# A change to a kernel

A Trainium2 kernel in raw Bass. Each change is traced through the code before it is run; then its result is given, and at the end why.

## The inputs

From the reference program:

~~~python
kernel_name = 'mk_lm_tower_d1_tok_ids1024_r4_c0cdb6'
~~~

The reference program's inputs, by name, type and shape:

~~~text
x: int32 [4, 1024]
L0_tok_coeff_weight: float32 [50257, 4]
L0_tok_base_embed_weight: float32 [4, 256]
L0_tok_lang_bias: float32 [4, 256]
L0_attn_Wv: float32 [256, 256]
L0_attn_bv: float32 [256]
L0_attn_Wo: float32 [256, 256]
L0_attn_bo: float32 [256]
L0_ffn_moe_router: float32 [256, 8]
L0_ffn_moe_w13: float32 [8, 256, 1024]
L0_ffn_moe_w2: float32 [8, 512, 256]
~~~

## The kernel

This version passes the check below. Parts that the changes do not touch are left out, as marked.

~~~python
import math
from contextlib import ExitStack
import concourse.bass as bass
from concourse import mybir
F32 = mybir.dt.float32
BF16 = mybir.dt.bfloat16
F16 = mybir.dt.float16
I32 = mybir.dt.int32
U32 = mybir.dt.uint32
ALU = mybir.AluOpType
ACT = mybir.ActivationFunctionType
X = mybir.AxisListType.X
ds = bass.ds
P = 128
NBATCH, S, D = 4, 1024, 256
T = NBATCH * S
NT = T // P
KT = S // P
H = 16
DK = D // H
NB = 4
NA = NB + 1
E, FF = 8, 512
PART = 32
NSPLIT = 6
HG = H // 4
XR0 = 64
XC0 = XR0 + NA
XROWS = XC0 + NB
QROWS = XROWS + NA * NA
ONE_PAIR = 0x3F803F80
NJ = D // DK
# ... lines 33 to 36 left out
LEAD = 16
# ... lines 38 to 40 left out
XW = D + 2
DE = D + E
SLOTS = T // P
TROWS = 3 * P
# ... lines 45 to 58 stand in the diff
class Parts:
    pass
class Carve:
    def __init__(self, room):
        self.room, self.at = room, 0
    def __call__(self, name, shape, dt=F32):
        size = 2 if dt in (BF16, F16) else 4
        n = math.prod(shape[1:])
        words = -(-n * size // 4)
        view = self.room[0:shape[0], self.at:self.at + words]
        self.at += -(-words // 8) * 8
        assert self.at <= self.room.shape[1], (name, self.at, self.room.shape)
        if dt != F32:
            view = view.bitcast(dt)
        if n * size % 4:
            view = view[:, 0:n]
        if len(shape) > 2:
            names = "abcdef"[0:len(shape) - 1]
            view = view.rearrange(f"p ({' '.join(names)}) -> p {' '.join(names)}", **dict(zip(names[1:], shape[2:])))
        return view
class Chain:
    def __init__(self, eng, sem):
        self.eng, self.sem, self.n = eng, sem, 0
    def __call__(self, instruction):
        self.n += 1
        instruction.then_inc(self.sem, 1)
# ... lines 85 to 91 stand in the diff
    m5T, bv_s = early("m5T", [P, 2, NA]), early("bv_s", [P, 2])
    rep, kmov, m5_rows = early("rep", [P, 2, PART]), early("kmov", [P, 2, H, PART]), early("m5_rows", [P, 2, PART])
    k1, k2, kres = early("k1", [PART, H * PART], BF16), early("k2", [PART, H * PART], BF16), early("kres", [PART, H * PART])
# ... lines 95 to 103 left out
    z_c, xa = xtok[:, :, XC0:XROWS], xtok[:, :, XR0:XC0]
    pool_step = sem("a_pool_step")
    x_in, small_in, wv_in, later_in = sem("x_in"), sem("small_in"), sem("wv_in"), sem("later_in")
    const_ready, gathered = sem("const_ready"), [sem(f"gathered{b}") for b in range(NBATCH)]
    kr_ready, kq_in, kr_copied, kr_saved = sem("kr_ready"), sem("kq_in"), sem("kr_copied"), sem("kr_saved")
    dve_out, pe_step, va_zeroed, xq_set = sem("w_dve_out"), sem("w_pe_step"), sem("va_zeroed"), sem("xq_set")
    submax, exped, xtok_ready, va_ready = sem("submax"), sem("exped"), sem("xtok_ready"), sem("va_ready")
    ak_ready, xT_mm, xT_copied = sem("ak_ready"), sem("xT_mm"), sem("xT_copied")
    ak_mm, ak_copied, xq_copied = sem("ak_mm"), sem("ak_copied"), sem("xq_copied")
    own_mm, own_read, krb_ready = sem("own_mm"), sem("own_read"), sem("krb_ready")
    consts_ready, heads_in = sem("consts_ready"), sem("heads_in")
# ... lines 115 to 124 left out
    h1s, xn, rows = tmp("h1s", [P, 2, 2, DE]), tmp("xn", [P, 2, D]), tmp("rows", [P, 2, 2, XW], I32)
    rows_h, rows_f = rows[:].bitcast(F16), rows[:].bitcast(F32)
    top, top_i, top_f = tmp("top", [P, 2, 8]), tmp("top_i", [P, 2, 8], U32), tmp("top_f", [P, 2, 2])
    picked, chosen = tmp("picked", [P, 4, E]), tmp("chosen", [P, 2, E], BF16)
# ... lines 129 to 134 stand in the diff
    WB = 3
    count_i, tiles = tmp("count_i", [P, E], I32), tmp("tiles", [P, E])
    first = [tmp(f"first{i}", [P, E]) for i in range(4)]
# ... lines 138 to 141 left out
    slot_i, second_i = tmp("slot_i", [P, LCOLS], I32), tmp("second_i", [P, LCOLS], I32)
    te_f = qf[0:1].rearrange("p g q -> p (g q)").bitcast(F32)[:, 0:(E - 1) * LCOLS].rearrange("p (e t) -> p e t", e=E - 1)
    te_sum = tmp("te_sum", [1, LCOLS])
# ... lines 145 to 153 stand in the diff
    w_raw = tmp("w_raw", [P, WB, 2 * FF])
# ... lines 155 to 157 left out
    scores_ready, exp_done, summed = sem("scores_ready"), sem("exp_done"), sem("a_summed")
# ... lines 159 to 162 left out
    h_mm, h_copied, chosen_ready = sem("h_mm"), sem("h_copied"), sem("chosen_ready")
    rank_mm, rank_read, pos_ready = sem("rank_mm"), sem("rank_read"), sem("pos_ready")
# ... lines 165 to 167 left out
    w_in, w_hi, w_lo = [sem(f"w_in{k}") for k in range(WB)], sem("w_hi"), sem("w_lo")
    wo_in, blank_in, ex_in = sem("wo_in"), sem("blank_in"), sem("ex_in")
    router_mm, router_copied = sem("router_mm"), sem("router_copied")
    blk_ready, pair_mm, pair_copied = sem("blk_ready"), sem("pair_mm"), sem("pair_copied")
    near_ready, near_mm = sem("near_ready"), sem("near_mm")
    row_ready, table_in, table_copied, table_turned = sem("row_ready"), sem("table_in"), sem("table_copied"), sem("table_turned")
    scaled, halved, hot_ready = sem("scaled"), sem("halved"), sem("hot_ready")
    idx_ready, flags_ready, zeroed = sem("idx_ready"), sem("flags_ready"), sem("zeroed")
    kept, lead_row_ready, lead_in = sem("kept"), sem("lead_row_ready"), sem("lead_in")
    lead_copied, lead_turned, lead_ready = sem("lead_copied"), sem("lead_turned"), sem("lead_ready")
    hid_ready, y_copied = sem("hid_ready"), sem("y_copied")
    ACC, UB = 6, 7
    ROWB, NEARB = (0, 3), 3
    LAST = GROUPS - 1
    BC, BCT, PROD, M5T, KMOV, MMASK = range(1, 7)
    ZT, TRI, TOT = 256, 288, 288 + 2 * E
    pieces = []
    for e in range(E):
        for c in range(2):
            pieces.append((w13[e, P * c:P * c + P, :], g.w13_p[:, 0, c, e, :], g.w13_p[:, 1, c, e, :]))
# ... lines 188 to 199 stand in the diff
        return item // GITEMS, item % GITEMS // 8, item % 8 // 4, item % 4
# ... lines 201 to 206 stand in the diff
        out_rows = out[0:T].rearrange("(t p) d -> p t d", p=P)
        x_rows = g.xrows.rearrange("(t p) d -> p t d", p=P)
        def load(n):
            if n >= WB:
                sp.wait_ge(w_lo, n - WB + 1)
            sp.dma_start(raw(n), pieces[n][0]).then_inc(w_in[n % WB], 16)
        def store_h(grp):
            t = tile_of(grp, 0)
            sp.wait_ge(h_copied, 2 * grp + 2)
            sp.dma_start(out_rows[:, t:t + 2], h1s[:, grp % 2, :, 0:D]).then_inc(h_stored[grp % 2], 16)
        def store_x(grp):
            t = tile_of(grp, 0)
            sp.wait_ge(rows_ready, grp + 1)
            sp.dma_start(x_rows[:, t:t + 2], rows[:, grp % 2]).then_inc(x_stored[grp % 2], 16)
        def weights_and_keys():
# ... lines 222 to 231 left out
            sp.dma_start(g.woT_s[:, :, 0:D], ins["woT"].rearrange("(c p) e -> p c e", p=P)).then_inc(later_in, 16)
            sp.dma_start(wo_s, ins["wo"].rearrange("(c p) d -> p c d", p=P)).then_inc(wo_in, 16)
# ... lines 234 to 240 left out
            sp.dma_start(g.resid[XC0:XROWS, :], g.bt_ext[:]).then_inc(ex_in, 16)
        def heads_of_batches():
# ... lines 243 to 268 stand in the diff
                    sp.wait_ge(consts_ready, 1)
                for n in range(TROWS // P):
                    sp.dma_start(g.table[P * n:P * n + P, :], g.blank[:]).then_inc(blank_in, 16)
            if grp >= 1:
# ... lines 273 to 290 stand in the diff
                store_x(LAST)
            tiles_of.turn_x(sp, j % XBUF, j // XBUF + 1)
        if initial:
            sp.wait_ge(heads_in, 16 * (NBATCH - 1))
            sp.wait_ge(kr_saved, 16)
        for k in range(2):
            sp.wait_ge(h_stored[k], 16 * (GROUPS // 2))
            sp.wait_ge(x_stored[k], 16 * (GROUPS // 2))
    def tensor(pe):
        def query_product(grp, half):
# ... lines 301 to 303 left out
            if initial and half == 0 and grp == 1:
                pe.wait_ge(pair_copied, KT // 2)
# ... lines 306 to 310 left out
            pe.matmul(PS[:, UB, :], g.krb[:, b % 2, P * hg:P * hg + P],
                      g.xq[:, S * b + 512 * half:S * b + 512 * half + 512], start=True, stop=True).then_inc(u_mm, 1)
        def scores(u):
            if u >= BUFS:
                pe.wait_ge(exp_done, u - BUFS + 1)
            for i, item in enumerate(unit_items(u)):
                grp, kt, c, slot = place_of(item)
                if item % GITEMS in (0, 4):
                    pe.wait_ge(qf_ready, 2 * grp + 1 + c)
                if initial and item % (HG * GITEMS) == 0:
                    pe.wait_ge(ak_copied, grp // HG + 1)
# ... lines 322 to 325 left out
        def sums(quad):
            grp, kt, c, _ = place_of(4 * quad)
            if quad % GQUADS == 0 and grp >= 1:
                pe.wait_ge(acc_copied, grp)
            if initial and quad % (HG * GQUADS) == 0:
# ... lines 331 to 337 stand in the diff
        def fold(grp):
            pe.wait_ge(acc_copied, grp + 1)
# ... lines 340 to 345 stand in the diff
            batch = preparing(grp, 1)
            if batch is not None:
                pe.wait_ge(xT_copied, 2 * batch + 2)
# ... lines 349 to 361 left out
        def tile_rows(grp, kk):
# ... lines 363 to 371 left out
            else:
                pe.wait_ge(h_copied, 2 * grp + 1)
            pe.matmul(PS[:, UB, 0:DE], g.xT[0:XROWS, P * t:P * t + P], g.resid[:], start=True, stop=False)
            pe.matmul(PS[:, UB, 0:DE], z_blk[:, grp % 2, kk, :], g.pair[:, t % KT, :], start=False, stop=True).then_inc(h_mm, 1)
# ... lines 376 to 379 left out
        def last_rows():
            pe.wait_ge(z_placed, LAST + 1)
            for kk in range(2):
                t = tile_of(LAST, kk)
                pe.matmul(PS[:, ROWB[kk], 0:DE], z_blk[:, LAST % 2, kk, :], g.pair[:, t % KT, :], start=False, stop=True).then_inc(h_mm, 1)
        def slot_table():
# ... lines 386 to 388 left out
            pe.wait_ge(table_copied, 1)
# ... lines 390 to 403 stand in the diff
            tiles_of.wait_rows(pe, j + XBUF)
            tiles_of.down(pe, j % XBUF, j, now)
            tiles_of.up(pe, j % XBUF, j + XBUF, coming)
        def rank(grp):
            pe.wait_ge(chosen_ready, grp + 1)
            pe.wait_ge(u_read, min(2 * grp + 6, 2 * GROUPS))
            batch = preparing(grp + 1, 1)
            if batch is not None:
                pe.wait_ge(xT_copied, 2 * batch + 1)
# ... lines 413 to 505 left out
        def after(quad):
            grp, at = quad // GQUADS, quad % GQUADS
# ... lines 508 to 539 left out
            if at == ready and initial and grp == GROUPS - HG:
                pe.wait_ge(u_read, 2 * grp + 4)
# ... lines 542 to 548 stand in the diff
                turn_tokens(preparing(grp, 1), 1, UB)
            if at == 15 and preparing(grp, 2):
                pe.wait_ge(rank_read, grp)
# ... lines 552 to 556 left out
        if initial:
# ... lines 558 to 561 left out
            pe.wait_ge(kq_in, 16 * NA)
# ... lines 563 to 569 left out
        for u in range(UNITS):
# ... lines 571 to 575 left out
            while 4 * quad + 3 < WIDE * u and 4 * quad + 3 < ITEMS:
# ... lines 577 to 580 left out
                    after(quad)
# ... lines 582 to 588 stand in the diff
        lead_up(0)
        while quad < ITEMS // 4:
# ... lines 591 to 593 left out
        tiles_of.wait_rows(pe, 1)
# ... lines 595 to 597 left out
        tiles_of.wait_rows(pe, 2)
        lead_up(2)
        turn(LAST)
        tiles_of.wait_rows(pe, 3)
# ... lines 602 to 614 left out
    def gpsimd(pool):
        def low(n):
            pool.wait_ge(w_hi, n + 1)
            pool.tensor_tensor(pieces[n][2], raw(n), pieces[n][1], ALU.subtract).then_inc(w_lo, 1)
# ... lines 619 to 626 left out
        def lead_rows():
            for k in range(2):
                pool.wait_ge(noted[k], 64 * ((CUT + 2 - k) // 2))
            pool.wait_ge(lead_row_ready, 1)
# ... lines 631 to 636 stand in the diff
                pool.wait_ge(h_stored[k], 16 * ((CUT + 2 - k) // 2))
                pool.wait_ge(x_stored[k], 16 * ((CUT + 2 - k) // 2))
            for j in range(XBUF):
                tiles_of.gather(pool, j)
        def gather(batch):
            for t in range(KT * batch, KT * batch + KT):
                pool.indirect_dma_start(g.cw[:, t, :], None, ins["coeff"],
# ... lines 644 to 652 stand in the diff
            step(pool.memset(g.xT[0:XR0, 0:S], 0.0))
            step(pool.memset(own_head, 1.0))
            step(pool.affine_select(own_head, own_head, [[1, S]], ALU.is_ge, 0.0, 0, -NR))
            pool.affine_select(own_head, own_head, [[-1, S]], ALU.is_ge, 0.0, NR - 1, NR).then_inc(heads_ready, 1)
# ... lines 657 to 670 left out
            pool.sem_inc(consts_ready, 1)
# ... lines 672 to 688 left out
        for grp in range(GROUPS):
            if preparing(grp, 2) is not None:
# ... lines 691 to 711 stand in the diff
            pool.wait_ge(noted[k], 64 * ((GROUPS - k) // 2))
# ... lines 713 to 718 left out
        for k in range(2):
            pool.wait_ge(h_stored[k], 16 * (GROUPS // 2))
            pool.wait_ge(x_stored[k], 16 * (GROUPS // 2))
    def scalar(act):
        token_units = {(GITEMS * HG * (batch - 1) + 4 * 12) // WIDE: batch for batch in range(1, NBATCH)} if initial else {}
        gap_units = {(GITEMS * (grp + 2) + 4 * 9) // WIDE: grp for grp in range(GROUPS - 2)}
# ... lines 725 to 733 stand in the diff
        def first_tokens():
# ... lines 735 to 737 left out
            for half in range(2):
                act.wait_ge(xT_mm, half + 1)
                act.copy(g.xT[XR0:QROWS, 512 * half:512 * half + 512], PS[XR0:QROWS, half, :]).then_inc(xT_copied, 1)
# ... lines 741 to 744 left out
            act.copy(g.ak[:, 0:S], PS[:, 2, :].bitcast(BF16)).then_inc(ak_copied, 1)
        def last_rows():
# ... lines 747 to 751 left out
            act.copy(rows_h[:, LAST % 2, :, 0:D], xn[:]).then_inc(halved, 1)
        if initial:
            first_tokens()
        for u in range(UNITS):
            act.wait_ge(scores_ready, u + 1)
            if u >= RING:
                act.wait_ge(summed, (WIDE * (u - RING) + WIDE - 1) // 4 + 1)
            n, buf, at = len(unit_items(u)), WIDE * (u % BUFS), WIDE * (u % RING)
# ... lines 760 to 764 left out
                exponents(token_units[u])
# ... lines 766 to 778 stand in the diff
                gap_exp(LAST)
            tiles_of.copy_y(act, j % XBUF, j)
            tiles_of.silu(act, j % XBUF, j + XBUF)
    def vector(dve):
        link = Chain(dve, dve_step)
        def query_features(grp, half):
# ... lines 785 to 792 left out
            if half == 0 and grp >= 2:
                dve.wait_ge(scores_ready, (GITEMS * (grp - 1) - 1) // WIDE + 1)
# ... lines 795 to 816 left out
        def copy_rows(grp, kk):
            dve.wait_ge(h_mm, 2 * grp + kk + 1)
            if kk == 0 and grp >= 2:
                dve.wait_ge(h_stored[grp % 2], 16 * (grp // 2))
            dve.tensor_copy(h1s[:, grp % 2, kk, :], PS[:, ROWB[kk] if grp == LAST else UB, 0:DE]).then_inc(h_copied, 1)
        def choose(grp):
            logit = h1s[:, grp % 2, :, D:DE]
            dve.wait_ge(h_copied, 2 * grp + 2)
# ... lines 825 to 834 left out
        def normalise(grp):
            h = h1s[:, grp % 2, :, 0:D]
# ... lines 837 to 848 stand in the diff
                link(dve.scalar_tensor_tensor(t1[:], y[:], scale, y[:], ALU.mult, ALU.mult))
                link(dve.tensor_tensor(t1[:], t1[:], var[:], ALU.mult))
                link(dve.scalar_tensor_tensor(y[:], t1[:], -3.0, y[:], ALU.add, ALU.mult))
# ... lines 852 to 858 stand in the diff
            h = h1s[:, grp % 2, :, 0:D]
# ... lines 860 to 869 left out
        def last_slots():
# ... lines 871 to 876 left out
            for k in range(4):
                dve.tensor_scalar(row_hot[:, k, :], g.iota_r[:], at_row[:, k:k + 1], None, ALU.is_equal)
                hot = dve.tensor_scalar(tile_hot[:, k, :], g.iota_r[:, 0:LCOLS], at_tile[:, k:k + 1],
# ... lines 880 to 891 stand in the diff
            link(dve.tensor_copy(count_i[:], lead_gap[:]))
            link(dve.tensor_scalar(count_i[:], count_i[:], 7, None, ALU.logical_shift_right))
            link(dve.tensor_copy(full[:], count_i[:]))
            src = full
            for i, step in enumerate((1, 2, 4)):
                dve.tensor_copy(lead_at[i][:, 0:step], src[:, 0:step])
                link(dve.tensor_tensor(lead_at[i][:, step:], src[:, step:], src[:, 0:E - step], ALU.add))
                src = lead_at[i]
            link(dve.tensor_tensor(lead_at[3][:], src[:], full[:], ALU.subtract))
            dve.tensor_scalar(lead_at[0][:, 0:E - 1], lead_at[3][:, 1:E], g.row_no[:], None, ALU.is_le)
            dve.tensor_scalar(taken[:], lead_at[3][:], -1.0, float(LEAD), ALU.mult, ALU.add)
            link(dve.tensor_scalar(lead_gap[:, 0:E - 1], full[:, 0:E - 1], -1.0, float(SLOTS), ALU.mult, ALU.add))
# ... lines 904 to 909 stand in the diff
            link(dve.tensor_tensor(lead_te[:], g.iota_r[0:1, 0:LEAD].unsqueeze(1).to_broadcast([1, E - 1, LEAD]),
                                   lead_at[3][0:1, 1:E].unsqueeze(2).to_broadcast([1, E - 1, LEAD]), ALU.is_ge))
            link(dve.tensor_scalar(jump[:, 0:E - 1], jump[:, 0:E - 1], float(SLOTS), None, ALU.add))
            link(dve.tensor_reduce(lead_sum[:], lead_te[:].rearrange("p e t -> p t e"), X, ALU.add))
            dve.tensor_copy(g.tile_expert[:, 1:LEAD + 1], lead_sum[:])
        def lead_copy():
            dve.wait_ge(lead_in, 16)
            dve.tensor_copy(lead_f[:], lead_s[:]).then_inc(lead_copied, 1)
        def lead_slots():
            dve.wait_ge(lead_turned, 1)
            link(dve.tensor_tensor(lead_slot[:], PS[:, UB, 0:LEAD], g.spare_row[:, 0:LEAD], ALU.min))
            dve.tensor_scalar(g.idx_tok[:, 0:LEAD], lead_slot[:], 1, None, ALU.logical_shift_right).then_inc(lead_ready, 1)
            dve.tensor_scalar(lead_second[:], lead_slot[:], 1, None, ALU.bitwise_and).then_inc(lead_ready, 1)
            dve.wait_ge(lead_ready, 2)
            dve.tensor_copy(g.second[:, 0:LEAD], lead_second[:]).then_inc(lead_ready, 1)
# ... lines 925 to 1155 left out
        def router_out():
# ... lines 1157 to 1165 left out
            dve.tensor_copy(g.resid[0:H, :], PS[0:H, UB, 64:64 + DE]).then_inc(router_copied, 1)
# ... lines 1167 to 1182 left out
        if initial:
            dve.scalar_tensor_tensor(g.krb[0:PART, 1, :], k2[:], g.part_c[0:PART, 1:2], kres[:], ALU.mult, ALU.add)
# ... lines 1185 to 1190 stand in the diff
                own_top(preparing(grp - 1, 2), UB)
            if grp == (1 if initial else 0):
# ... lines 1193 to 1203 left out
            if grp >= 1:
# ... lines 1205 to 1216 stand in the diff
                tokens_normal(preparing(grp, 1))
# ... lines 1218 to 1231 left out
            if initial and grp == 0:
# ... lines 1233 to 1242 stand in the diff
            if preparing(grp, 0):
# ... lines 1244 to 1248 left out
            if initial and grp == GROUPS - HG:
# ... lines 1250 to 1257 stand in the diff
        lead_hidden(1)
        place_blocks(LAST)
# ... lines 1260 to 1286 left out
def row_maxima(g, sem, tmp):
    PS = g.PS
    xTr, xtile = tmp("xTr", [P, T]), tmp("xtile", [XROWS, 2, P])
    part, rest = tmp("rm_part", [H, 2, 512], BF16), tmp("rm_rest", [H, 2, 512])
    u_s, rmax = tmp("u_s", [P, HG, 4, P]), tmp("rmax", [P, NT, H])
    kr = tmp("rm_kr", [XC0, H * PART])
    kr_back, back = sem("rm_kr_back"), sem("rm_back")
    zeroed, replicated, u_mm, u_copied = sem("rm_zeroed"), sem("rm_replicated"), sem("rm_u_mm"), sem("rm_u_copied")
# ... lines 1295 to 1304 stand in the diff
        sp.dma_start(kr[XR0:XC0, :], g.kr_rows).then_inc(kr_back, 16)
        sp.wait_ge(replicated, 64)
        sp.wait_ge(kr_back, 16)
    def vector(dve):
        dve.sem_inc(u_copied, FREE)
        dve.sem_inc(maxed, FREE)
# ... lines 1311 to 1316 stand in the diff
                dve.wait_ge(u_mm, t + FREE)
                dve.tensor_copy(xtile[XR0:XC0, 0, :], g.xT[XR0:XC0, ds(t * P, P)]).then_inc(tile_in, 1)
                dve.wait_ge(u_mm, t + 1 + FREE)
                dve.wait_ge(scored, t * H + FREE)
# ... lines 1321 to 1324 left out
                for h in range(H):
                    dve.wait_ge(scored, t * H + h + 1 + FREE)
                    m = 2 + 2 * (h % 2)
                    dve.tensor_reduce(rmax[:, ds(t, 1), h], PS[:, m:m + 2, :].rearrange("p b k -> p (b k)").unsqueeze(1), X, ALU.max).then_inc(maxed, 1)
        dve.wait_ge(maxed, NT * H + FREE)
        dve.tensor_scalar(rmax[:], rmax[:], -1.0, None, ALU.mult).then_inc(negated, 1)
        link = Chain(dve, taken)
# ... lines 1332 to 1334 left out
        for n in range(8):
            dve.wait_ge(turned, n + 1)
            shift = PS[0:H, n, :]
            spread = g.xq[:, S * (n // 2):S * (n // 2) + S].rearrange("p (j r) -> p r j", j=NJ)[:, 32 * (n % 2):32 * (n % 2) + 32, :]
# ... lines 1339 to 1345 left out
    def tensor(pe):
# ... lines 1347 to 1350 left out
        with pe.Fori(0, NBATCH) as b:
            with pe.Fori(0, KT) as q:
                t = b * KT + q
                pe.wait_ge(tile_in, t + 1)
                pe.wait_ge(u_copied, t + FREE)
# ... lines 1356 to 1359 left out
                pe.wait_ge(u_copied, t + 1 + FREE)
                for h in range(H):
                    m = 2 + 2 * (h % 2)
                    pe.wait_ge(maxed, t * H + max(h - 1, 0) + FREE)
# ... lines 1364 to 1371 left out
            last.then_inc(turned, 1)
# ... lines 1373 to 1386 stand in the diff
    up_mm, sp_step = sem("up_mm"), sem("sp_step")
    silu_done, hid_ready, split_step, hid_split = sem("silu_done"), sem("hid_ready"), sem("split_step"), sem("hid_split")
# ... lines 1389 to 1398 left out
    def turn_x(sp, k, round_):
        sp.wait_ge(xs_in[k], 16 * round_ + 16)
        sp.sem_inc(sp_step, 1)
        sp.dma_start_transpose(xsT[:, k], xs[:, k, 0:4 * P]).then_inc(xT_in[k], 16)
    def turn_hidden(sp, k, j):
        sp.wait_ge(hid_split, j + 1)
        sp.sem_inc(sp_step, 1)
# ... lines 1406 to 1426 left out
    def lead_gather(pool, j):
        if j == XBUF:
            pool.sem_inc(y_free, XBUF + 1)
        next_gather(pool, j, 1)
# ... lines 1431 to 1533 left out
    def scalar(act):
        def body(i, last):
            for k in range(XBUF):
# ... lines 1537 to 1540 left out
                elif k == 0:
                    act.wait_ge(hid_turned, 1)
                    act.copy(hidT[XBUF - 1][:, 0:4, :], PS[:, HTB, :].rearrange("p (c r) -> p c r", c=4)).then_inc(hi_ready, 1)
        steps(act, body)
    def vector(dve):
        def body(i, last):
            for k in range(XBUF):
# ... lines 1548 to 1550 left out
                else:
                    dve.wait_ge(hi_ready, 1)
                    dve.tensor_tensor(hidT[k][:, 4:8, :], PS[:, HTB, :].rearrange("p (c r) -> p c r", c=4), hidT[k][:, 0:4, :],
# ... lines 1554 to 1559 stand in the diff
    return x
def tower(nc, ins, out):
    with ExitStack() as whole:
        def held(name, shape, dt=F32):
            return whole.enter_context(nc.sbuf_tensor(name, shape, dt))
        made = {}
        def sem(name):
            if name not in made:
                made[name] = whole.enter_context(nc.semaphore(name))
            return made[name]
        g = Parts()
        g.PS = whole.enter_context(nc.psum_tensor("PS", [P, 8, 512], F32))
        g.xrows = nc.dram_tensor("xrows", (T, XW), I32, kind="Internal").ap()
# ... lines 1573 to 1579 stand in the diff
        g.ident = held("ident", [P, P])
        g.identb = held("identb", [P, P], BF16)
# ... lines 1582 to 1588 left out
        g.part_r, g.part_c, g.row_no = held("part_r", [P, 1]), held("part_c", [P, 2]), held("row_no", [P, 1])
        g.flag, g.more, g.warm = held("flag", [1, 1], I32), held("more", [1, 1], I32), held("warm", [1, 1])
# ... lines 1591 to 1611 stand in the diff
        late = w13_room[:, E - 1:E].rearrange("p e f -> p (e f)")
# ... lines 1613 to 1621 left out
        sp_a, pool_a, dve_a, act_a, pe_a = attention(g, ins, out, sem, Carve(room[:]), Carve(early), Carve(late), True, x_a)
        used = [made[name] for name in made if name != "met" and name not in by_software and not name.startswith("gathered")]
        sp_r, dve_r, pe_r = row_maxima(g, sem, Carve(room[:]))
        x_b = experts(g, out, sem_again)
        sp_b, pool_b, dve_b, act_b, pe_b = attention(g, ins, out, sem_again, Carve(room[:]), Carve(early), Carve(late), False, x_b)
# ... lines 1627 to 1685 left out
~~~

## The check

Each version is built for the chip and then run in the instruction-level simulator with its race detector on. The run must end, and the outputs must be finite and agree with the reference within bounds. A version can fail by a data race, a semaphore race, a deadlock, NaN or inf, wrong values, a read of memory that it has not written, or a refusal by the build. The simulator fills memory that was never written with NaN and refuses most reads of bytes that still belong to an earlier tile.

## Change 1, to the kernel above

~~~diff
--- before.py
+++ after.py
@@ -45,14 +45,15 @@
 FREE = 2
 XBUF = 4
 WIDE, BUFS, RING = 3, 2, 4
-EARLY = 3
+EARLY = 5
 GROUPS = NBATCH * HG
 GITEMS = 4 * 2 * KT
 GQUADS = GITEMS // 4
 ITEMS = GROUPS * GITEMS
 UNITS = -(-ITEMS // WIDE)
-CUT = GROUPS - 3
+CUT = GROUPS - 4
 KEPT = NBATCH - 1
+VALUES = 8 + T // P * PART
 EPS = 1e-5
 ROOM = 11000
 TINY = 1e-30
@@ -85,7 +86,7 @@
         self.eng.wait_ge(self.sem, self.n)
 def attention(g, ins, out, sem, tmp, early, late, initial, tiles_of):
     PS, w13, w2 = g.PS, ins["w13"], ins["w2"]
-    wo_s = g.shared[:, EARLY * 4 * D + RING * WIDE * 512:].rearrange("p (c d) -> p c d", c=2)
+    wo_s = g.wo_s.rearrange("p (c d) -> p c d", c=2)
     base_s, lb_s, cst_s = early("base_s", [NB, D]), early("lb_s", [NB, D]), early("cst_s", [NB, D])
     bt, bc, msum = g.bt_ext[:, 0:D], early("bc", [NB, D]), early("msum", [NB, 2])
     wvT_s, bc_bc = early("wvT_s", [P, 2, D]), early("bc_bc", [P, 2, NB, NB])
@@ -129,6 +130,7 @@
     run = tmp("run", [P, 2, 2, E])
     place, prod = tmp("place", [P, 2, E]), tmp("prod", [P, 2, 2 * E])
     pos, pos_i = tmp("pos", [P, 4]), tmp("pos_i", [P, 2, 4], I32)
+    moments = tmp("moments", [P, 2, 2])
     stats, var, seed = tmp("stats", [P, 2, 6]), tmp("var_h", [P, 2]), tmp("seed", [P, 2], I32)
     mean, spread, y, t1 = tmp("mean", [P, 2]), tmp("spread", [P, 2]), tmp("y", [P, 2]), tmp("t1_h", [P, 2])
     rstd, gap, even = tmp("rstd_h", [P, 2]), tmp("gap", [P, 2, 2, 2]), tmp("even", [P, 2])
@@ -145,9 +147,9 @@
     full, taken, lead_gap = tmp("full", [P, E]), tmp("taken", [P, E]), tmp("lead_gap", [P, E])
     lead_at = [tmp(f"lead_at{i}", [P, E]) for i in range(4)]
     jump, row_from, late_at = tmp("jump", [P, E]), tmp("row_from", [P, 1]), tmp("late_at", [P, E])
-    by_wo = Carve(g.shared[:, EARLY * 4 * D + RING * WIDE * 512:])
-    lead_row, lead_s, lead_f = tmp("lead_row", [P, 1], I32), by_wo("lead_s", [LEAD, P], I32), by_wo("lead_f", [LEAD, P])
-    lead_te, lead_sum = by_wo("lead_te", [1, E - 1, LEAD]), by_wo("lead_sum", [1, LEAD])
+    by_lead = Carve(tiles_of.lead_room)
+    lead_row, lead_s, lead_f = tmp("lead_row", [P, 1], I32), by_lead("lead_s", [LEAD, P], I32), by_lead("lead_f", [LEAD, P])
+    lead_te, lead_sum = by_lead("lead_te", [1, E - 1, LEAD]), by_lead("lead_sum", [1, LEAD])
     lead_slot, lead_second = tmp("lead_slot", [P, LEAD], I32), tmp("lead_second", [P, LEAD], I32)
     late_no, at_tile = tmp("late_no", [P, 2, 2]), tmp("at_tile", [P, 4])
     at_row, at_row_i = tmp("at_row", [P, 4]), tmp("at_row_i", [P, 4], I32)
@@ -188,12 +190,18 @@
     for e in range(E):
         pieces.append((w2[e].rearrange("(c p) d -> p c d", p=P), g.w2_p[:, 0, :, e, :], g.w2_p[:, 1, :, e, :]))
     W13 = 2 * E
-    BESIDE = W13 + EARLY
+    pieces = pieces[0:W13 - 2] + pieces[W13:W13 + EARLY] + pieces[W13 - 2:W13] + pieces[W13 + EARLY:]
+    SPLIT = W13 - 2 + EARLY
+    BEFORE = GROUPS - HG
     def raw(n):
         piece = w_raw[:, n % WB, :]
-        return piece if n < W13 else piece.rearrange("p (c d) -> p c d", c=4)
+        return piece if len(pieces[n][1].shape) == 2 else piece.rearrange("p (c d) -> p c d", c=4)
     def pieces_of(grp):
-        return range(BESIDE * grp // GROUPS, BESIDE * (grp + 1) // GROUPS)
+        if grp < BEFORE:
+            return range(SPLIT * grp // BEFORE, SPLIT * (grp + 1) // BEFORE)
+        rest, left = len(pieces) - SPLIT, HG - 1
+        at = grp - BEFORE
+        return range(SPLIT + rest * min(at, left) // left, SPLIT + rest * min(at + 1, left) // left)
     def unit_items(u):
         return range(WIDE * u, min(WIDE * u + WIDE, ITEMS))
     def place_of(item):
@@ -201,6 +209,9 @@
     def preparing(grp, step):
         batch = grp // HG + 1
         return batch if initial and grp % HG == step and batch < NBATCH else None
+    def value_rows(t, c):
+        at = 8 + PART * t - 8 * c
+        return g.va[:, at:at + PART]
     def tile_of(grp, kk):
         return KT * (grp // HG) + 2 * (grp % HG) + kk
     def sync(sp):
@@ -243,26 +254,24 @@
             sp.wait_ge(heads_ready, 1)
             for b in range(1, NBATCH):
                 sp.dma_start(g.xT[0:XR0, S * b:S * b + S], g.xT[0:XR0, 0:S]).then_inc(heads_in, 16)
-        def keep_keys():
+        def keep_batches():
             sp.wait_ge(ak_copied, KEPT)
             sp.wait_ge(xq_copied, KEPT)
+            sp.wait_ge(xT_copied, 2 * KEPT)
+            sp.wait_ge(heads_in, 16 * (NBATCH - 1))
             sp.dma_start(g.kept_ak, g.ak[:, 0:S * KEPT]).then_inc(kept, 16)
             sp.dma_start(g.kept_xq, g.xq[:, 0:S * KEPT]).then_inc(kept, 16)
-        def keep_tokens():
-            sp.wait_ge(va_ready, KEPT)
-            sp.wait_ge(xT_copied, 2 * KEPT)
-            sp.wait_ge(heads_in, 16 * (NBATCH - 1))
-            sp.dma_start(g.kept_va, g.va[:, 0:KT * KEPT].rearrange("p t c r -> p (t c r)")).then_inc(kept, 16)
             sp.dma_start(g.kept_xT, g.xT[0:XROWS, 0:S * KEPT]).then_inc(kept, 16)
         if initial:
             weights_and_keys()
         for grp in range(GROUPS):
             for n in pieces_of(grp):
                 load(n)
-            if initial and grp == CUT - 1:
-                keep_keys()
-            if initial and grp == CUT:
-                keep_tokens()
+            if initial and grp == CUT - 2:
+                keep_batches()
+            if grp == LAST:
+                for j in range(XBUF):
+                    tiles_of.turn_x(sp, j, 0)
             if grp == 0:
                 if initial:
                     heads_of_batches()
@@ -273,18 +282,10 @@
                 store_h(grp - 1)
             if grp >= 2:
                 store_x(grp - 2)
-        for n in range(BESIDE, BESIDE + WB):
-            load(n)
-        for j in range(XBUF):
-            tiles_of.turn_x(sp, j, 0)
-        later = iter(range(BESIDE + WB, len(pieces)))
         for j in range(LEAD - XBUF):
             tiles_of.turn_hidden(sp, j % XBUF, j)
             if j == 0:
                 store_x(LAST - 1)
-            for n in later:
-                load(n)
-                break
             if j == 3:
                 store_h(LAST)
             if j == 7:
@@ -331,7 +332,7 @@
                 pe.wait_ge(va_ready, grp // HG + 1)
             pe.wait_ge(exp_done, (4 * quad + 3) // WIDE + 1)
             for slot in range(4):
-                last = pe.matmul(PS[32 * slot:32 * slot + 32, ACC, :], g.va[:, KT * (grp // HG) + kt, c, :],
+                last = pe.matmul(PS[32 * slot:32 * slot + 32, ACC, :], value_rows(KT * (grp // HG) + kt, c),
                                  prob[:, (4 * quad + slot) % (RING * WIDE), :],
                                  start=kt == 0 and c == 0, stop=kt == KT - 1 and c == 1)
             last.then_inc(summed, 1)
@@ -340,6 +341,8 @@
             pe.wait_ge(u_read, min(2 * grp + 4, 2 * GROUPS))
             if grp >= 1:
                 pe.wait_ge(rank_read, grp)
+            if grp == LAST - 1:
+                pe.wait_ge(lead_ready, 1)
             if initial and grp == 0:
                 pe.wait_ge(consts_ready, 1)
                 pe.wait_ge(pair_copied, KT)
@@ -390,14 +393,12 @@
             pe.matmul(PS[:, 0, 0:LCOLS], table_f[:], g.ident[:, 0:LCOLS], start=False, stop=True).then_inc(table_turned, 1)
         def lead_table():
             pe.wait_ge(lead_copied, 1)
-            pe.wait_ge(rank_read, LAST)
+            pe.wait_ge(rank_read, LAST - 1)
             pe.matmul(PS[:, UB, 0:LEAD], lead_f[:], g.ident[0:LEAD, 0:LEAD], start=True, stop=True).then_inc(lead_turned, 1)
         def lead_up(j):
             tiles_of.up(pe, j % XBUF, j, tiles_of.expert(pe, j))
         def lead_step(j):
             now, coming = tiles_of.expert(pe, j), tiles_of.expert(pe, j + XBUF)
-            if j == 0:
-                pe.wait_ge(w_lo, len(pieces))
             if j == 1:
                 pe.wait_ge(rank_read, GROUPS)
             tiles_of.wait_hidden(pe, j)
@@ -542,7 +543,7 @@
                 worst_own()
             if at == (10 if grp == LAST else 14) and grp >= 1:
                 rank(grp - 1)
-            if at == 11 and grp == LAST:
+            if at == 0 and grp == LAST:
                 lead_table()
             if at == 15 and preparing(grp, 1):
                 pe.wait_ge(rank_read, grp)
@@ -582,7 +583,7 @@
                 quad += 1
         if waiting is not None:
             after(waiting)
-        pe.wait_ge(w_lo, W13)
+        pe.wait_ge(w_lo, len(pieces))
         pe.wait_ge(lead_ready, 3)
         pe.wait_ge(exp_done, UNITS - 2)
         tiles_of.wait_rows(pe, 0)
@@ -631,6 +632,7 @@
             pool.indirect_dma_start(lead_s[:], None, g.table,
                                     bass.IndirectOffsetOnAxis(lead_row[0:LEAD].bitcast(U32), 0),
                                     bounds_check=TROWS - 1, oob_is_err=True).then_inc(lead_in, 16)
+        def first_rows():
             pool.wait_ge(zeroed, 1)
             pool.wait_ge(lead_ready, 1)
             for k in range(2):
@@ -644,9 +646,8 @@
                                         bass.IndirectOffsetOnAxis(g.xi[:, t:t + 1].bitcast(U32), 0)).then_inc(gathered[batch], 16)
         def values(batch):
             pool.wait_ge(xtok_ready, batch + 1)
-            for c in range(2):
-                last = pool.tensor_copy(g.va[:, KT * batch:KT * batch + KT, c, 8 * c:8 * c + NA], xa)
-            last.then_inc(va_ready, 1)
+            rows_of = g.va[:, 8:VALUES].rearrange("p (t r) -> p t r", r=PART)
+            pool.tensor_copy(rows_of[:, KT * batch:KT * batch + KT, 0:NA], xa).then_inc(va_ready, 1)
         def constants():
             step = Chain(pool, pool_step)
             own_head = g.xT[0:H, 0:S]
@@ -691,21 +692,23 @@
                 values(preparing(grp, 2))
             if initial and grp == GROUPS - HG:
                 pool.wait_ge(krb_ready, NBATCH)
+            if initial and grp == 1:
+                pool.wait_ge(pair_copied, KT)
+            if grp == BEFORE + 1:
+                pool.wait_ge(h_copied, 2 * BEFORE)
+                if initial:
+                    pool.wait_ge(kept, 48)
+            if grp == CUT + 2:
+                lead_rows()
             for n in pieces_of(grp):
                 pool.wait_ge(w_in[n % WB], 16 * (n // WB + 1))
                 pool.tensor_copy(pieces[n][1], raw(n)).then_inc(w_hi, 1)
                 low(n)
-            if grp == LAST:
-                lead_rows()
+            if grp == CUT + 2:
+                first_rows()
             if grp >= 1:
                 note(grp - 1)
-        for n in range(BESIDE, len(pieces)):
-            low(n)
-            if n == BESIDE:
-                tiles_of.lead_gather(pool, XBUF)
-            if n == BESIDE + 2:
-                tiles_of.lead_gather(pool, XBUF + 1)
-        for j in range(XBUF + 2, 2 * XBUF):
+        for j in range(XBUF, 2 * XBUF):
             tiles_of.lead_gather(pool, j)
         pool.wait_ge(row_ready, 1)
         for k in range(2):
@@ -725,9 +728,6 @@
         def gap_exp(grp):
             act.wait_ge(gap_ready, grp + 1)
             act.activation(gap[:, grp % 2, 1, :], gap[:, grp % 2, 0, :], ACT.Exp).then_inc(gap_done, 1)
-        def high(n):
-            act.wait_ge(w_in[n % WB], 16 * (n // WB + 1))
-            act.copy(pieces[n][1], raw(n)).then_inc(w_hi, 1)
         def exponents(batch):
             act.wait_ge(submax, batch + 1)
             act.activation(g.cw[:, KT * batch:KT * batch + KT], g.cw[:, KT * batch:KT * batch + KT], ACT.Exp).then_inc(exped, 1)
@@ -766,13 +766,9 @@
         gap_exp(GROUPS - 2)
         act.activation(g.warm[0:1, 0:1], g.ident[0:1, 0:1], ACT.Silu)
         act.sem_inc(y_copied, FREE)
-        act.wait_ge(summed, ITEMS // 4)
-        act.wait_ge(w_hi, BESIDE)
+        act.wait_ge(summed, ITEMS // 4 - 1)
         for j in range(XBUF):
-            high(BESIDE + j)
             tiles_of.silu(act, j, j)
-        for n in range(BESIDE + XBUF, len(pieces)):
-            high(n)
         for j in range(LEAD - XBUF):
             if j == 2:
                 last_rows()
@@ -837,12 +833,10 @@
             for kk in range(2):
                 last = dve.bn_stats(stats[:, kk, :], h[:, kk, :])
             link(last)
-            dve.tensor_tensor(mean[:], stats[:, :, 1], stats[:, :, 4], ALU.add)
-            dve.tensor_tensor(var[:], stats[:, :, 2], stats[:, :, 5], ALU.add)
-            link(dve.tensor_tensor(spread[:], stats[:, :, 1], stats[:, :, 4], ALU.subtract))
-            link(dve.tensor_tensor(spread[:], spread[:], spread[:], ALU.mult))
-            link(dve.tensor_scalar(spread[:], spread[:], 0.25, EPS, ALU.mult, ALU.add))
-            link(dve.scalar_tensor_tensor(var[:], var[:], 1.0 / D, spread[:], ALU.mult, ALU.add))
+            for kk in range(2):
+                last = dve.bn_aggr(moments[:, kk, :], stats[:, kk, :])
+            link(last)
+            link(dve.tensor_scalar(var[:], moments[:, :, 1], EPS, None, ALU.add))
             link(dve.tensor_scalar(seed[:], var[:].bitcast(I32), 1, None, ALU.logical_shift_right))
             link(dve.tensor_scalar(y[:].bitcast(I32), seed[:], -1.0, 1597463007.0, ALU.mult, ALU.add))
             for scale in (1.0, 0.25, 0.0625):
@@ -852,7 +846,7 @@
             dve.tensor_tensor(spread[:], top[:, :, 1], top[:, :, 0], ALU.subtract)
             link(dve.tensor_scalar(rstd[:], y[:], -0.125, None, ALU.mult))
             dve.tensor_tensor(gap[:, grp % 2, 0, :], spread[:], rstd[:], ALU.mult).then_inc(gap_ready, 1)
-            link(dve.scalar_tensor_tensor(mean[:], mean[:], -0.5, rstd[:], ALU.mult, ALU.mult))
+            link(dve.scalar_tensor_tensor(mean[:], moments[:, :, 0], -1.0, rstd[:], ALU.mult, ALU.mult))
             if grp == LAST:
                 dve.sem_inc(scaled, 1)
         def normal_rows(grp):
@@ -880,12 +874,13 @@
                                         late_no[:, k // 2, k % 2:k % 2 + 1], ALU.is_equal, ALU.mult)
             hot.then_inc(hot_ready, 1)
         def rows_cleared():
+            if initial:
+                dve.wait_ge(kept, 48)
+            dve.memset(tiles_of.rows, 0.0).then_inc(zeroed, 1)
+            dve.sem_inc(hid_ready, FREE)
+        def late_numbers():
             t = tile_of(LAST, 0)
             dve.tensor_scalar(late_no[:], g.pair_no[:, t:t + 2, :].rearrange("p t k -> p k t"), float(-4 * T), None, ALU.add)
-            if initial:
-                dve.wait_ge(kept, 64)
-            dve.memset(tiles_of.rows, 0.0).then_inc(zeroed, 1)
-            dve.sem_inc(hid_ready, FREE)
         def lead_tiles():
             count = run[:, (CUT + 1) % 2, 0, :]
             link(dve.tensor_tensor(lead_gap[:], count, g.expert_base[:], ALU.subtract))
@@ -904,6 +899,7 @@
             link(dve.tensor_tensor(lead_gap[:, 0:E - 1], lead_gap[:, 0:E - 1], lead_at[0][:, 0:E - 1], ALU.mult))
             link(dve.reduce_sum(lead_gap[:, E - 1:E], lead_gap[:, 0:E - 1], X))
             dve.tensor_tensor(lead_row[:], lead_gap[:, E - 1:E], g.row_no[:], ALU.add).then_inc(lead_row_ready, 1)
+        def lead_counts():
             link(dve.scalar_tensor_tensor(taken[:], taken[:], 0.0, full[:], ALU.max, ALU.min))
             dve.tensor_tensor(jump[:, 0:E - 1], taken[:, 1:E], taken[:, 0:E - 1], ALU.subtract)
             dve.tensor_tensor(row_from[:], g.row_no[:], taken[:, 0:1], ALU.add)
@@ -1185,6 +1181,8 @@
             dve.memset(g.resid[:], 0.0)
             pairs_first()
         for grp in range(GROUPS):
+            if grp == LAST:
+                lead_slots()
             if preparing(grp - 1, 1):
                 tokens_out(preparing(grp - 1, 1), 1)
             if preparing(grp - 1, 2):
@@ -1205,12 +1203,10 @@
                 place_blocks(grp - 1)
             if grp >= 2:
                 places_out(grp - 2)
-            if grp == LAST:
-                lead_tiles()
             if grp >= 1:
                 copy_rows(grp - 1, 0)
-            if grp == LAST:
-                rows_cleared()
+            if grp == CUT + 2:
+                lead_tiles()
             if preparing(grp, 0):
                 tokens_shifted(preparing(grp, 0))
             if preparing(grp, 1):
@@ -1233,10 +1229,10 @@
                 pairs_last()
             if grp >= 2:
                 weigh(grp - 2)
+            if grp == CUT + 2:
+                rows_cleared()
             if grp == LAST:
-                lead_copy()
                 rank_read_out(grp - 1)
-                lead_slots()
                 places_out(grp - 1)
                 normalise(grp - 1)
                 normal_rows(grp - 1)
@@ -1250,8 +1246,12 @@
                 flag_out()
             if 1 <= grp < LAST:
                 rank_read_out(grp - 1)
+            if grp == CUT + 2:
+                lead_copy()
             dve.wait_ge(summed, GQUADS * (grp + 1))
             dve.tensor_scalar(acc_s[:], PS[:, ACC, :], TINY, None, ALU.add).then_inc(acc_copied, 1)
+        lead_counts()
+        late_numbers()
         lead_hidden(0)
         weigh(LAST - 1)
         fold_out(LAST)
@@ -1295,10 +1295,9 @@
     tile_in, scored, maxed, negated = sem("rm_tile_in"), sem("rm_scored"), sem("rm_maxed"), sem("rm_negated")
     turned, taken = sem("rm_turned"), sem("rm_taken")
     def sync(sp):
-        for there, here in ((g.ak[:, 0:S * KEPT], g.kept_ak), (g.xq[:, 0:S * KEPT], g.kept_xq), (g.xT[0:XROWS, 0:S * KEPT], g.kept_xT),
-                            (g.va[:, 0:KT * KEPT].rearrange("p t c r -> p (t c r)"), g.kept_va)):
+        for there, here in ((g.ak[:, 0:S * KEPT], g.kept_ak), (g.xq[:, 0:S * KEPT], g.kept_xq), (g.xT[0:XROWS, 0:S * KEPT], g.kept_xT)):
             sp.dma_start(there, here).then_inc(back, 16)
-        sp.wait_ge(back, 64)
+        sp.wait_ge(back, 48)
         sp.wait_ge(zeroed, 2)
         for k in range(4):
             sp.dma_start(xTr[32 * k:32 * k + NA, :], g.xT[XR0:XC0, 0:T]).then_inc(replicated, 16)
@@ -1311,6 +1310,7 @@
         dve.memset(xTr[:], 0.0).then_inc(zeroed, 1)
         dve.memset(u_s[:], 0.0).then_inc(zeroed, 1)
         dve.wait_ge(zeroed, 2)
+        dve.wait_ge(back, 48)
         with dve.Fori(0, NBATCH) as b:
             with dve.Fori(0, KT) as q:
                 t = b * KT + q
@@ -1373,14 +1373,15 @@
     return sync, vector, tensor
 def experts(g, out, sem):
     PS = g.PS
-    tail = Carve(g.shared[:, E * 4 * D:])
     by_keys, by_queries = Carve(g.ak[:, 0:S * KEPT].bitcast(F32)), Carve(g.xq[:, 0:S * KEPT].bitcast(F32))
-    by_tokens, by_values = Carve(g.xT_room[:, 0:S * KEPT]), Carve(g.va[:, 0:KT * KEPT].rearrange("p t c r -> p (t c r)"))
+    by_units = Carve(g.ring)
     xs_w, xsT = by_queries("xs", [P, XBUF, XW], I32), by_keys("xsT", [P, XBUF, 4, P], F16)
     xs, rows = xs_w[:].bitcast(F16), by_queries.room[:, 0:XBUF * XW]
-    hid, act_s = tail("hid", [P, FF]), by_keys("act_s", [P, FF])
-    halves, y_s = by_tokens("halves", [P, XBUF, 2, FF], BF16), by_tokens("y_s", [P, XBUF, D])
-    hidT = [by_values(f"hidT{k}", [P, 8, P], BF16) for k in range(XBUF - 1)] + [tail("hidT3", [P, 8, P], BF16)]
+    hidT = [by_units(f"hidT{k}", [P, 8, P], BF16) for k in range(3)] + [by_keys("hidT3", [P, 8, P], BF16)]
+    halves = by_units("halves", [P, XBUF, 2, FF], BF16)
+    hid, act_s = by_units("hid", [P, FF]), by_units("act_s", [P, FF])
+    y_s = by_units("y_s", [P, XBUF, D])
+    lead_room = by_queries("lead", [P, 400])
     weight = by_queries("weight", [P, 2])
     xs_in, hT_in = [sem(f"xs_in{k}") for k in range(XBUF)], [sem(f"hT_in{k}") for k in range(XBUF)]
     y_out = [sem("y_out0"), sem("y_out1")]
@@ -1554,6 +1555,7 @@
                                       ALU.subtract).then_inc(lo_ready, 1)
         steps(dve, body)
     x = Parts()
+    x.lead_room = lead_room
     x.rows, x.turn_x, x.turn_hidden, x.gather, x.lead_gather = rows, turn_x, turn_hidden, gather, lead_gather
     x.expert, x.wait_rows, x.wait_hidden, x.up, x.down, x.silu, x.copy_y, x.hidden, x.halved = expert, wait_rows, wait_hidden, up, down, silu, copy_y, hidden, halved
     x.sync, x.gpsimd, x.vector, x.scalar, x.tensor = sync, gpsimd, vector, scalar, tensor
@@ -1573,7 +1575,6 @@
         g.kr_rows = nc.dram_tensor("kr_rows", (NA, H * PART), F32, kind="Internal").ap()
         g.kept_ak = nc.dram_tensor("kept_ak", (P, S * KEPT), BF16, kind="Internal").ap()
         g.kept_xq = nc.dram_tensor("kept_xq", (P, S * KEPT), BF16, kind="Internal").ap()
-        g.kept_va = nc.dram_tensor("kept_va", (P, KT * KEPT * 2 * PART), F32, kind="Internal").ap()
         g.kept_xT = nc.dram_tensor("kept_xT", (XROWS, S * KEPT), F32, kind="Internal").ap()
         g.slots = nc.dram_tensor("slots", (TROWS * P, 1), I32, kind="Internal").ap()
         g.table = g.slots.rearrange("(a b) o -> a (b o)", b=P)
@@ -1591,21 +1592,23 @@
         g.idx_tok, g.second = held("idx_tok", [P, ECOLS], I32), held("second", [P, ECOLS])
         g.tile_expert = held("tile_expert", [1, ECOLS + 1], I32)
         g.iota_e = g.iota_r[:, 0:E]
-        g.shared = held("shared", [P, EARLY * 4 * D + RING * WIDE * 512 + 2 * D])
-        g.ring = g.shared[:, EARLY * 4 * D:EARLY * 4 * D + RING * WIDE * 512]
+        shared = held("shared", [P, (EARLY - 1) * 4 * D + 2 * D + 2 * DE + T])
+        apiece = Carve(shared[:])
+        apiece("w2_first", [P, (EARLY - 1) * 4 * D])
+        g.wo_s, g.woT_s, g.xT_room = apiece("wo_s", [P, 2 * D]), apiece("woT_s", [P, 2, DE]), apiece("xT", [P, T])
+        g.ring = held("ring", [P, RING * WIDE * 512])
         g.pair, g.resid = held("pair", [P, KT, DE]), held("resid", [XROWS, DE])
-        g.xT_room = held("xT", [P, T])
         g.xT = g.xT_room[0:QROWS]
-        g.woT_s, g.bt_ext, g.bcT = held("woT_s", [P, 2, DE]), held("bt_ext", [NB, DE]), held("bcT", [P, 2, NB])
+        g.bt_ext, g.bcT = held("bt_ext", [NB, DE]), held("bcT", [P, 2, NB])
         g.rt_s, g.bo_col, g.bo_s = held("rt_s", [P, 2, E]), held("bo_col_s", [P, 2]), held("bo_s", [1, D])
         g.m_rep, g.j_mask = held("m_rep", [P, H, NA]), held("j_mask", [P, 2, NJ])
         g.krb, g.pat, g.xq = held("krb", [P, 2, H * PART], BF16), held("pat", [H, H * PART], BF16), held("xq", [P, T], BF16)
         g.ak = held("ak", [P, T], BF16)
-        g.va = held("va", [P, NT, 2, PART])
+        g.va = held("va", [P, VALUES])
         g.xi, g.cw, g.vb = held("xi", [P, NT], I32), held("cw", [P, NT, NB]), held("vb", [P, NB * NB])
         w13_room = held("w13_p", [P, E, 4 * FF])
         g.w13_p = w13_room[:].rearrange("p e f -> p (e f)").bitcast(BF16).rearrange("p (e w c f) -> p w c e f", e=E, w=2, c=2)
-        g.w2_p = g.shared[:, 0:E * 4 * D].bitcast(BF16).rearrange("p (e w c d) -> p w c e d", w=2, c=4, e=E)
+        g.w2_p = shared[:, 0:E * 4 * D].bitcast(BF16).rearrange("p (e w c d) -> p w c e d", w=2, c=4, e=E)
         room = held("room", [P, ROOM])
         met = sem("met")
         early = w13_room[:, 0:E - 1].rearrange("p e f -> p (e f)")
~~~

### Trace

1. Inventory, in diff order.
 - Constants: `EARLY` 5, `CUT` 12, `VALUES` 1032. `wo_s` moves to `g.wo_s`.
 - New `moments`. `lead_s`, `lead_f`, `lead_te`, `lead_sum` move into `tiles_of.lead_room`.
 - `pieces` reordered, with new `raw` and `pieces_of`; `value_rows` over a flat `g.va`.
 - sync: `keep_batches` (48 counts) at group 10, `turn_x` at group 15, late loads gone.
 - PE: `fold(14)` waits `lead_ready`, `lead_table` runs at quad 240, waits `w_lo` 24 before `lead_up(0)`.
 - Pool: gates at groups 1 and 13, `lead_rows`/`first_rows` at group 14, all splitting done in the loop.
 - ACT: `high` gone, `summed` wait 255.
 - DVE: `bn_aggr`; `lead_tiles` at 14 with its second half cut off as `lead_counts`, called after the loop; `lead_slots` at the start of 15.
 - `row_maxima`, `experts` and `tower`: restore and carve layout.

2. Carves. `shared` has 4096+512+528+4096 = 9232 words; all pieces are multiples of 8, so they fit. `g.w2_p` takes 8192 words: expert 4 covers `wo_s` and most of `woT_s`, experts 5 to 7 reach xT column 3056, below 3072. In the ring (6144 words): hidT 1536, halves to 3584, hid to 4096, act_s to 4608, y_s to 5632. Keys: 1024+512 = 1536, exact. Queries: 1032+400+8 = 1440 of 1536. Lead: 128+128+112+16 = 384 of 400. All assertions hold. The unchanged users of `g.ring`, now a tensor handle, are left out.

3. Pieces. Groups 0 to 11 take `19*grp//12`: group 0 gets 0, group 1 gets 1 and 2, group 11 gets 17 and 18. Group 12 gets 19, group 13 gets 20 and 21, group 14 gets 22 and 23, group 15 none; 24 in all. Is xT destroyed too soon by piece 21 (w2 expert 5)? Pool first waits `h_copied` 24, thus the rows of groups 0 to 11, and `kept` 48. Their xT tiles are consumed and saved. Positions 19 and 20 (w13 expert 7) follow `krb_ready`. Piece 18 over `wo_s` follows `pair_copied` KT. The load of 23 waits `w_lo` 21, which Pool reaches in group 13. No cycle. What else lives in the early room stands in lines left out.

4. Values. `va` holds tile t at 8+32t, five columns. c=0 reads 8+32t to 40+32t: values at offsets 0 to 4. c=1 reads 32t to 32t+32: values at offsets 8 to 12, with zero columns of the tile before in front. Tile 31 ends at 1032. That is the old layout, overlapped, and `va_ready` still counts one per batch.

5. Does ACT overwrite probabilities when it waits only for `summed` 255? The quad outstanding is 255, items 1020 to 1023, slots 0 to 3, words 0 to 2047. `act_s` is at 4096, slot 8, read last by quad 254. `hid` is written by DVE, which has waited for 256. This closes.

6. Lead table order. DVE at group 14: `lead_tiles` raises `lead_row_ready`; Pool gathers after `noted` 448 and 384 (groups 0 to 12, the last noted at Pool group 13); DVE `lead_copy` raises `lead_copied`; PE at quad 240 waits `rank_read` 14 and turns it into UB; DVE `lead_slots` at the start of group 15 raises `lead_ready` to 3. `acc_copied` 15 precedes quad 240, so DVE and PE do not block each other. `count` uses run slot 1, before `rank_read_out(13)`, the same distance from `CUT` as before. Pool `first_rows` needs h_stored and x_stored through group 12, which sync issues by group 14. No cycle. `bn_aggr` gives mean and population variance, so the factor -1.0 replaces -0.5 correctly.

7. The cut of `lead_tiles`. `def lead_counts():` is put in front of the `taken` line, so everything below belongs to it, up to `dve.tensor_copy(g.tile_expert[:, 1:LEAD + 1], lead_sum[:])`. Who now writes `tile_expert` before its first reader? Formerly that copy stood in `lead_tiles`, ahead of `lead_slots` on DVE. A PE that waited `lead_ready` 3 came after the links and the waits of `lead_slots`. Now `lead_ready` reaches 3 at the start of group 15, with `lead_counts` still far ahead.

8. Following PE: after `pe.wait_ge(lead_ready, 3)` and `exp_done` comes `lead_up(0)`, which calls `tiles_of.up(pe, ..., tiles_of.expert(pe, j))`. Only afterwards does `while quad < ITEMS // 4` issue the remaining sums. DVE reaches `lead_counts()` after its group 15 wait `dve.wait_ge(summed, GQUADS * (grp + 1))`, that is 256. The 256th increment is issued by PE behind `lead_up(0)`: quad 255 needs exp_done 342, and the loop before handles only quads whose items lie below `WIDE * u`, at most 1023, so item 1023's quad is left for afterwards. Hence the write cannot precede the PE's lookup for tile 0 on any schedule.

9. Could that lookup avoid the buffer? The body of `expert` is left out. The table made by `lead_sum` counts expert starts at or below each tile number and goes to columns 1 to 16, one for each lead tile, tile 0 included; `expert(pe, j)` is the only visible source of the weight index. `lead_up(2)` also stands before `turn(LAST)`, with no visible wait on a DVE instruction behind `lead_counts`. Later lookups in `lead_step` come after `turn(LAST)` and are probably ordered by the fold. A wait hidden inside `expert` for anything later on DVE would turn this into a hang.

10. Kind of failure. The tile 0 read is followed by PE's sums, whose increment DVE waits for before writing; read and write are thus ordered, the wrong way round. It is not a data race for tile 0 but a read of an element nobody has written. An earlier zero fill of `tile_expert`, not visible, would soften this to races at tiles 1 and 2.

11. Weighing. Layout, values, pieces and lead gather hold. The order inversion on `tile_expert` is certain on every schedule if `expert` reads the table for the first tiles. The forecast is a read of never-written memory at `lead_up(0)`, with a race on the next tiles as runner-up.

Verdict before the run: it reads memory that it has not written, or goes out of bounds (chance of passing: 27 in 100).

### Result

The version read memory that it had not written, or went out of bounds.

~~~text
RuntimeError: Attempt to read data for sbuf tensor tile_expert (id: 27) accessed memory that's uninitialized
~~~

## Trying a fix

Steps 7 and 8 found it: `tile_expert` in the message is the buffer that `lead_counts()` fills only after `summed` 256, behind PE's `lead_up(0)`. The table must be written before `lead_ready` reaches 3, so the call belongs before `lead_slots()`, after `rows_cleared()` has waited for `kept` 48.

~~~diff
--- before.py
+++ after.py
@@ -1183,4 +1183,5 @@
         for grp in range(GROUPS):
             if grp == LAST:
+                lead_counts()
                 lead_slots()
             if preparing(grp - 1, 1):
@@ -1251,5 +1252,4 @@
             dve.wait_ge(summed, GQUADS * (grp + 1))
             dve.tensor_scalar(acc_s[:], PS[:, ACC, :], TINY, None, ALU.add).then_inc(acc_copied, 1)
-        lead_counts()
         late_numbers()
         lead_hidden(0)
~~~

DVE then writes the table before the instructions that raise `lead_ready` to 3, which PE awaits before its first lookup. The inputs `full`, `taken` and `lead_at` come from group 14, and `lead_te` and `lead_sum` lie past the zeroed rows in saved query space. `lead_counts` holds no wait for another engine, so no cycle is added. The remaining risk is a fault elsewhere in this large change, in the early room, the carves or left-out waits, that the early stop hid. Chance of passing: 77 in 100.

The patched version passed the check.

The run confirms that the table is written before PE's lookups and that no further fault stops this check; the patched version was not run on a chip. The patch cures the fault and gives up only the deferral of `lead_counts()` past the loop. "must be written before `lead_ready` reaches 3" is too strict: it is enough that the write is ordered before some increment that PE awaits before `lead_up(0)`.

## Why change 1 failed

The deciding rule, that a read needs its write before it, comes from the code's order; the refusal is the simulator's. Before the change the copy stood ahead of `lead_slots()` on DVE, so the wait for `lead_ready` 3 covered it. Without the move, a wait on PE before `lead_up(0)` for the write in `lead_counts()` would deadlock (not run). A chip would be harmed: it would use leftover bytes as expert number.

The trace in hindsight. The forecast was right. Step 8 decided it: quad 255 is held back because 4*255+3 = 1023 is not below 1023. Step 9 rested on the left-out body of `expert`, and step 10 left open an earlier zero fill. The message settles that `tile_expert` is read, and that the bytes read had no earlier fill. The race named for tiles 1 and 2 was never reached; in the patched version the table is written ahead of `lead_slots()`, so the wait for `lead_ready` 3 covers those lookups too.

To carry over. When a function is cut in two and the second half is called later, list every buffer that half writes and check that each reader still comes after the write: a reader on the same engine must stand behind the new place, with a wait that covers the write or, for a compute write, an explicit drain between, and a reader on another engine must wait for an increment that is ordered after the write. Check too that the new place is not itself behind an increment that the reader issues after its read.
